# A change to a kernel

A Trainium2 kernel in raw Bass. Each change is traced through the code before it is run; then its result is given, and at the end why.

## The inputs

The reference program's inputs, by name, type and shape:

~~~text
x: float32 [8, 128, 256]
ctx_2048: float32 [8, 128, 256]
L0_attn_norm_w: float32 [256]
L0_attn_wq: float32 [2048, 256]
L0_attn_wk: float32 [2048, 256]
L0_attn_wv: float32 [2048, 256]
L0_attn_wo: float32 [256, 2048]
L0_attn_qA: float32 [16, 256]
L0_attn_qB: float32 [2048, 16]
L0_attn_kA: float32 [16, 256]
L0_attn_kB: float32 [2048, 16]
L0_attn_vA: float32 [16, 256]
L0_attn_vB: float32 [2048, 16]
L0_attn_oA: float32 [16, 2048]
L0_attn_oB: float32 [256, 16]
L0_xattn_time_decay: float32 [256]
L0_xattn_time_first: float32 [256]
L0_ffn_gate_cp: float32 [2033]
L0_ffn_up_cp: float32 [2033]
L0_ffn_down_cp: float32 [2033]
~~~

## The kernel

This version passes the check below. Parts that the changes do not touch are left out, as marked.

~~~python
from contextlib import ExitStack
import concourse.bass as bass
from concourse import mybir
F32 = mybir.dt.float32
F32R = mybir.dt.float32r
BF16 = mybir.dt.bfloat16
I32 = mybir.dt.int32
ALU = mybir.AluOpType
ACT = mybir.ActivationFunctionType
AX = mybir.AxisListType
P = 128
B, T, D = 8, 128, 256
H, DH = 16, 128
RANK = 16
WINDOW = 64
INTER = 1024
PAIRS = H // 2
GROUPS = 2
GB = B // GROUPS
GT = GB * T
DC = D // P
UNITS = PAIRS * GROUPS * 2
IB = INTER // P
# ... lines 24 to 26 left out
LN_EPS = 1e-5
LORA_SCALE = 1.0 / RANK
NO_STATE = -1e38
FORGET = -2e38
MASKED = -3e38
RING = 4
BLK_Q0, BLK_K0, BLK_LV = 0, 1, 2
BLK_Q1, BLK_K1, BLK_V0 = 3, 4, 5
BLK_Q2, BLK_K2, BLK_LWO, BLK_GEN = 7, 8, 9, 10
BLK_LQK0, BLK_Q3, BLK_K3, BLK_V1, BLK_LQK1 = 13, 14, 15, 16, 18
PAIR_BLOCKS = 19
FIRST_BLOCKS = 6
BLK_Q = [BLK_Q0, BLK_Q1, BLK_Q2, BLK_Q3]
BLK_K = [BLK_K0, BLK_K1, BLK_K2, BLK_K3]
# ... lines 41 to 47 stand in the diff
        k -= 1
    return FIRST_BLOCKS + PAIR_BLOCKS * p + k
def mid_at(p, k):
    return FIRST_MIDS + PAIR_MIDS * p + MID[k]
def bank_user_before(p, k):
    if k >= RING:
        return block_at(p, k - RING)
    if isinstance(p, int) and p == 0:
        return [0, 4, 5, 3][k]
    return block_at(p - 1, {0: BLK_V1, 1: BLK_V1 + 1, 2: BLK_LQK1, 3: BLK_K3}[k])
def wait_for(engine, sem, count):
    if isinstance(count, int) and count <= 0:
        return
    engine.wait_ge(sem, count)
def decoder_layer(nc, x, ctx_t, small, consts, lora_a, lora_b, w_qkv, w_o, knots, spline, piece, out):
    with ExitStack() as stack:
        def sb(name, shape, dt=F32):
            return stack.enter_context(nc.sbuf_tensor(name, shape, dt))
        def ps(name):
            return stack.enter_context(nc.psum_tensor(name, [P, 512], F32))
        def sem(name):
            return stack.enter_context(nc.semaphore(name))
        x_raw = sb("x_raw", [P, B, D])
        acc = sb("acc", [P, B, D])
        xt_hi = sb("xt_hi", [P, DC, B * T], F32R)
        xt_lo = sb("xt_lo", [P, DC, B * T], F32R)
        v_t = sb("v_t", [P, DC, B * T])
        cst = sb("cst", [P, 9, P])
        sm = sb("sm", [P, 3, DC])
# ... lines 77 to 85 left out
        w_raw = sb("w_raw", [P, 3, 512])
        wo_raw = sb("wo_raw", [P, 512])
        w_sum = sb("w_sum", [P, 2, 512])
        wqk = [[sb(f"wqk{hh}_{part}", [P, 4, P], F32R) for part in ("hi", "lo")] for hh in range(2)]
        wv = [sb(f"wv_{part}", [P, DC, 2 * DH], F32R) for part in ("hi", "lo")]
        wo = [sb(f"wo_{part}", [P, 2, D], F32R) for part in ("hi", "lo")]
        straight = [sb(f"straight{n}", [P, GB, T]) for n in range(2)]
        turned = [sb(f"turned{n}", [P, GB, T]) for n in range(2)]
        q_t = [sb(f"q_t{n}", [P, GB, T]) for n in range(2)]
        k_t = [sb(f"k_t{n}", [P, GB, T]) for n in range(2)]
        v_now = [sb(f"v_now{g}", [P, GB, 2 * DH]) for g in range(GROUPS)]
        prob = [sb(f"prob{n}", [P, GB, T]) for n in range(2)]
        pt = sb("pt", [P, GB, T])
        ot_hi = sb("ot_hi", [P, GB, T], F32R)
        ot_lo = sb("ot_lo", [P, GB, T], F32R)
        inner_parts = [(sb("inner_hi", [P, GB, T], F32R), sb("inner_lo", [P, GB, T], F32R)), (ot_hi, ot_lo)]
# ... lines 102 to 107 left out
        coef = sb("coef", [96, 2, CHUNK])
        coef_hi = sb("coef_hi", [96, 2, CHUNK], F32R)
        coef_lo = sb("coef_lo", [96, 2, CHUNK], F32R)
        made = sb("made", [P, 3, CHUNK])
        fw = [[sb(f"fw{w}_{part}", [P, COLUMNS], F32R) for part in ("hi", "lo")] for w in range(3)]
        squares = sb("squares", [P, D])
        sum_sq = sb("sum_sq", [P, B])
# ... lines 115 to 141 stand in the diff
        stored = sem("stored")
        squared, rms_step, rms_ready, x_normed = sem("squared"), sem("rms_step"), sem("rms_ready"), sem("x_normed")
        half_set = sem("half_set")
        small_cast, phi_cast = sem("small_cast"), sem("phi_cast")
        la_hi_ready, la_ready = sem("la_hi_ready"), sem("la_ready")
        blk_full, blk_mid, blk_free = sem("blk_full"), sem("blk_mid"), sem("blk_free")
        lb_hi_ready, lb_ready = sem("lb_hi_ready"), sem("lb_ready")
        w_hi_ready, w_ready = sem("w_hi_ready"), sem("w_ready")
        coef_made, coef_hi_ready, coef_ready = sem("coef_made"), sem("coef_hi_ready"), sem("coef_ready")
        piece_due = sem("piece_due")
        fw_hi_ready, fw_ready = sem("fw_hi_ready"), sem("fw_ready")
        turned_ready, q_ready, k_ready = sem("turned_ready"), sem("q_ready"), sem("k_ready")
        scores_ready, max_ready, exp_ready = sem("scores_ready"), sem("max_ready"), sem("exp_ready")
        inv_ready, prob_ready = sem("inv_ready"), sem("prob_ready")
        pt_full, pt_ready = sem("pt_full"), sem("pt_ready")
        ot_full, ot_hi_ready, ot_ready = sem("ot_full"), sem("ot_hi_ready"), sem("ot_ready")
        wo_full, acc_added = sem("wo_full"), sem("acc_added")
        stats_step, stats_ready, ln_step, ln_inv_ready, ln_ready = (
            sem("stats_step"), sem("stats_ready"), sem("ln_step"), sem("ln_inv_ready"), sem("ln_ready"))
        tables_step, tables_ready = sem("tables_step"), sem("tables_ready")
# ... lines 162 to 174 stand in the diff
                return dst, made[:, w, :].rearrange("p (i h) -> p h i", h=DC)
            per = CHUNK // IB
            dst = fw[w][part][:, :].rearrange("p (i h) -> p i h", i=IB)[:, :, bass.ds(per * p, per)]
            return dst, made[:, w, :].rearrange("p (h i) -> p i h", i=IB)
        block = stack.enter_context(nc.Block())
        @block.sync
        def _(sp):
            def three_times(dst, src):
                for n in range(3):
                    ins = sp.dma_start(dst[32 * n:32 * n + 32], src)
# ... lines 185 to 233 left out
        def _(pe):
# ... lines 235 to 242 left out
            def lora_qk(p, hh, k):
                bank = bank_for(p, k)
                for m in range(2):
                    for dc in range(DC):
                        n = 2 * m + dc
                        mm = pe.matmul(bank[:, P * n:P * n + P], la[:, m, P * dc:P * dc + P],
                                       lb[:, P * hh:P * hh + P], start=True, stop=True)
                mm.then_inc(blk_full, 1)
            def lora_v(p):
                bank = bank_for(p, BLK_LV)
                for dc in range(DC):
                    mm = pe.matmul(bank[:, 256 * dc:256 * dc + 256], la[:, 2, P * dc:P * dc + P],
# ... lines 255 to 300 left out
            def turn_probs(u, par):
                wait_for(pe, prob_ready, u + 1)
                wait_for(pe, ot_ready, u)
                for b in range(GB):
                    mm = pe.transpose(to_bank[:, T * b:T * b + T], prob[par][:, b, :], ident)
                mm.then_inc(pt_full, 1)
            def probs_v(u, p, c):
# ... lines 308 to 310 left out
                for b in range(GB):
                    mm = pe.matmul(to_bank[:, T * b:T * b + T], v_now[g][:, b, DH * hh:DH * hh + DH], pt[:, b, :],
                                   start=True, stop=True)
                mm.then_inc(ot_full, 1)
            def out_project(u, p, c):
# ... lines 316 to 320 left out
                for b in range(GB):
                    o = (ot_hi[:, b, :], ot_lo[:, b, :])
                    mm = product(wo_bank[b // 2][:, 256 * (b % 2):256 * (b % 2) + 256], o,
                                 [wo[part][:, hh, :] for part in range(2)], hh == 0 and b % 2 == 0, hh == 1)
                mm.then_inc(wo_full, 1)
            def slot(s, p, c):
                static = isinstance(s, int)
                active = not static or s < UNITS
                if c == 3 and (not static or p + 1 < PAIRS):
                    lora_qk(p, 0, BLK_LQK0)
                if active:
                    project(p, c, 0)
                if not static or 0 <= s - 1 < UNITS:
                    scores(s - 1, (c + 1) % 2)
                if active:
                    project(p, c, 1)
                if not static or 0 <= s - 2 < UNITS:
                    turn_probs(s - 2, c % 2)
                if not static or 0 <= s - 3 < UNITS:
                    out_project(s - 3, p - (c < 3), (c + 1) % 4)
                if active:
                    if c == 0:
                        lora_v(p)
                    if c == 1:
                        values(p, 0)
                    if c == 2:
                        lora_o(p)
                        spline_weights(p, 0)
                        spline_weights(p, 1)
                    if c == 3:
                        values(p, 1)
                        if not static or p + 1 < PAIRS:
                            lora_qk(p, 1, BLK_LQK1)
                if not static or 0 <= s - 2 < UNITS:
                    probs_v(s - 2, p - (c < 2), (c + 2) % 4)
                if active and c == 2:
                    spline_weights(p, 2)
            pe.wait_ge(got_cst, 16)
            for n in range(4):
                dc, g = n // 2, n % 2
                for j in range(GB):
                    b = GB * g + j
                    wait_for(pe, x_normed, b + 1)
                    mm = pe.transpose(ring[n][:, T * j:T * j + T], acc[:, b, P * dc:P * dc + P], ident)
                mm.then_inc(blk_full, 1)
            pe.wait_ge(la_ready, 1)
            pe.wait_ge(lb_ready, 1)
            for hh in range(2):
                pe.wait_ge(blk_free, 2 + hh)
                for m in range(2):
                    for dc in range(DC):
                        n = 2 * m + dc
                        mm = pe.matmul(ring[1 + hh][:, P * n:P * n + P], la[:, m, P * dc:P * dc + P],
                                       lb[:, P * hh:P * hh + P], start=True, stop=True)
                mm.then_inc(blk_full, 1)
            pe.wait_ge(blk_free, 4)
            pe.wait_ge(small_cast, 2)
            pe.wait_ge(phi_cast, 1)
            for s in range(4):
                slot(s, 0, s)
# ... lines 381 to 403 stand in the diff
                        for c in range(DC):
                            mm = pe.transpose(bank[:, 256 * n + P * c:256 * n + P * c + P], y_t[c][:, b, :], ident)
                    mm.then_inc(y_full, 1)
            def x2_to_features(g):
                wait_for(pe, ln_ready, GB * (2 + g + 1))
                for c, bank in enumerate((s_bank, to_bank)):
                    for j in range(GB):
                        mm = pe.transpose(bank[:, T * j:T * j + T], x_raw[:, GB * g + j, P * c:P * c + P], ident)
# ... lines 412 to 418 stand in the diff
                    a = [part[:, b, :] for part in inner_parts[n % 2]]
                    mm = product(wo_bank[b // 2][:, 256 * (b % 2):256 * (b % 2) + 256], a,
                                 [fw[2][part][:, 256 * ib:256 * ib + 256] for part in range(2)],
                                 ib == 0 and b % 2 == 0, ib == IB - 1)
                mm.then_inc(down_full, 1)
            def ffn(g):
                cols = slice(GT * g, GT * g + GT)
                wait_for(pe, x2t_ready, DC * (g + 1))
                for ib in range(IB):
# ... lines 428 to 445 stand in the diff
            ffn(0)
            y_to_tokens(1)
            x2_to_features(1)
            ffn(1)
        @block.scalar
        def _(act):
            copy = nc.scalar.activation
            def halves(p, c, m):
                k = (BLK_Q, BLK_K)[m][c]
                s = 4 * p + c
                wait_for(act, blk_full, block_at(p, k) + 1)
                wait_for(act, (q_ready, k_ready)[m], s)
                bank = ring[k % RING]
                flat = turned[m][:, :, :].rearrange("p b t -> p (b t)")
                copy(flat[0:64, :], bank[64:128, :], ACT.Copy)
                copy(flat[64:128, :], bank[0:64, :], ACT.Copy).then_inc(blk_mid, 1)
# ... lines 462 to 467 left out
            def flat3(t):
                return t.rearrange("p a b -> p (a b)")
# ... lines 470 to 482 left out
            def high_spline(p, w):
                wait_for(act, blk_free, block_at(p, BLK_GEN + w) + 1)
                dst, src = weight_views(w, p, 0)
# ... lines 486 to 490 left out
            def slot(s, p, c):
# ... lines 492 to 538 left out
            copy(phi[:, :, :], cst[:, 6:9, :], ACT.Copy).then_inc(phi_cast, 1)
            act.wait_ge(got_la, 48)
            copy(la[:, :, :], la_raw[:, :, :], ACT.Copy, scale=LORA_SCALE).then_inc(la_hi_ready, 1)
            lora_high(0)
            act.wait_ge(got_small, 16)
            for n in range(4):
                dc, g = n // 2, n % 2
                act.wait_ge(blk_full, n + 1)
                copy(xt_hi[:, dc, GT * g:GT * g + GT], ring[n][:, :], ACT.Copy, scale=sm[:, 0, dc:dc + 1]
                     ).then_inc(blk_mid, 1)
            copy(decay[:, :], sm[:, 1, :], ACT.Exp).then_inc(decay_exp, 1)
            for hh in range(2):
                act.wait_ge(blk_full, 5 + hh)
                high_weights(hh, flat3(wqk[hh][0][:, :, :]), 5 + hh)
            for s in range(4):
                slot(s, 0, s)
# ... lines 555 to 584 stand in the diff
                    wait_for(act, gate_used, n - 1)
# ... lines 586 to 600 stand in the diff
            def flat3(t):
                return t.rearrange("p a b -> p (a b)")
            def flat(t):
                return flat3(t[:, :, :])
            def low(dst, src, high):
                return v.tensor_tensor(dst, src, high.bitcast(F32), ALU.subtract)
            def cosine(p, c, m):
# ... lines 608 to 610 left out
                v.tensor_tensor(straight[m][:, :, :], ring[k % RING][:, :].rearrange("p (b t) -> p b t", b=GB),
                                rope_cos[m].unsqueeze(1).to_broadcast([P, GB, T]), ALU.mult).then_inc(blk_free, 1)
            def sum_weights(n, parity, k, blk, raw, got, count):
                wait_for(dve, blk_full, blk + 1)
                wait_for(dve, got, count)
# ... lines 616 to 626 left out
            def add_to_acc(u, p, g):
                wait_for(dve, wo_full, u + 1)
                wait_for(dve, acc_added, 1 + 4 * p)
                for j in range(2):
                    part = acc[:, GB * g + 2 * j:GB * g + 2 * j + 2, :]
# ... lines 632 to 643 left out
            def low_spline(p, w):
                wait_for(dve, fw_hi_ready, 3 * p + w + 1)
                dst, src = weight_views(w, p, 1)
                low(dst, src, weight_views(w, p, 0)[0]).then_inc(fw_ready, 1)
            def slot(s, p, c):
# ... lines 649 to 697 left out
            for b in range(B):
                wait_for(dve, rms_ready, 1)
                v.tensor_scalar(acc[:, b, :], x_raw[:, b, :], rms_inv[:, b:b + 1], None, ALU.mult).then_inc(x_normed, 1)
# ... lines 701 to 703 left out
            for n in range(4):
                dc, g = n // 2, n % 2
                cols = slice(GT * g, GT * g + GT)
                dve.wait_ge(blk_mid, n + 1)
                v.scalar_tensor_tensor(xt_lo[:, dc, cols], ring[n][:, :], sm[:, 0, dc:dc + 1],
                                       xt_hi[:, dc, cols].bitcast(F32), ALU.mult, ALU.subtract).then_inc(blk_free, 1)
            sum_weights(0, 0, 1, 4, w_raw[:, 0, :], got_w, 16)
            sum_weights(1, 1, 2, 5, w_raw[:, 1, :], got_w, 16)
            dve.wait_ge(blk_full, 4)
            v.tensor_scalar(acc[:, :, :], x_raw[:, :, :], 2.0, None, ALU.mult).then_inc(acc_added, 1)
            for s in range(4):
                slot(s, 0, s)
# ... lines 716 to 804 stand in the diff
                v.memset(decay_tab[c][:, :, :], 0.0).then_inc(tables_step, 1)
            dve.wait_ge(tables_step, 1 + DC)
            for c in range(DC):
                v.tensor_scalar(decay_tab[c][:, :, :], decay_tab[c][:, :, :], decay[:, c:c + 1], None, ALU.add
                                ).then_inc(tables_step, 1)
            dve.wait_ge(tables_step, 1 + 2 * DC)
            for c in range(DC):
                v.memset(decay_tab[c][:, :, 0:1], FORGET).then_inc(tables_step, 1)
# ... lines 813 to 840 stand in the diff
            def flat3(t):
                return t.rearrange("p a b -> p (a b)")
            def sine(p, c, m):
                s = 4 * p + c
                wait_for(pool, blk_mid, mid_at(p, (BLK_Q, BLK_K)[m][c]) + 1)
                gp.tensor_tensor(turned[m][:, :, :], turned[m][:, :, :],
                                 rope_sin[m].unsqueeze(1).to_broadcast([P, GB, T]), ALU.mult).then_inc(turned_ready, 1)
            def low_weights(n, parity, dst, high):
                wait_for(pool, w_hi_ready, n + 1)
                gp.tensor_tensor(dst, w_sum[:, parity, :], high.bitcast(F32), ALU.subtract).then_inc(w_ready, 1)
            def slot(s, p, c):
                static = isinstance(s, int)
                active = not static or s < UNITS
                if active and c == 1:
                    wait_for(pool, got_knots, 16 * (p + 1))
                    wait_for(pool, got_tab, 48 * (p + 1))
                    wait_for(pool, coef_ready, p)
                    gp.tensor_tensor(coef[:, :, :], spline_tab[:, :, :],
                                     knot_rows[:, :].unsqueeze(1).to_broadcast([96, 2, CHUNK]), ALU.mult
                                     ).then_inc(coef_made, 1)
                if active and c == 0 and (not static or p > 0):
                    low_weights(4 * p + 1, 1, flat3(wqk[1][1][:, :, :]), flat3(wqk[1][0][:, :, :]))
                if active:
                    sine(p, c, 0)
                if c == 3 and (not static or p + 1 < PAIRS):
                    low_weights(4 * p + 4, 0, flat3(wqk[0][1][:, :, :]), flat3(wqk[0][0][:, :, :]))
                if not static or 0 <= s - 1 < UNITS:
                    par = (c + 1) % 2
                    wait_for(pool, inv_ready, s)
                    gp.tensor_tensor(prob[par][:, :, :], prob[par][:, :, :],
                                     row_inv[:, :].unsqueeze(2).to_broadcast([P, GB, T]), ALU.mult
                                     ).then_inc(prob_ready, 1)
                if active:
                    sine(p, c, 1)
                if active and c == 0:
                    low_weights(4 * p + 2, 0, flat3(wv[1][:, :, :]), flat3(wv[0][:, :, :]))
                if active and c == 1:
                    wait_for(pool, coef_hi_ready, p + 1)
                    gp.tensor_tensor(flat3(coef_lo[:, :, :]), flat3(coef[:, :, :]),
                                     flat3(coef_hi[:, :, :]).bitcast(F32), ALU.subtract).then_inc(coef_ready, 1)
                if active and c == 2:
                    low_weights(4 * p + 3, 1, flat3(wo[1][:, :, :]), flat3(wo[0][:, :, :]))
            gp.memset(half[:, :], -0.5).then_inc(half_set, 1)
            pool.wait_ge(squared, B)
            gp.tensor_scalar(mean_sq[:, :], sum_sq[:, :], 1.0 / D, RMS_EPS, ALU.mult, ALU.add).then_inc(rms_step, 1)
            pool.wait_ge(rms_step, 1)
            pool.wait_ge(half_set, 1)
            gp.tensor_tensor(rms_inv[:, :], mean_sq[:, :], half[:, :], ALU.pow).then_inc(rms_ready, 1)
            for hh in range(2):
                low_weights(hh, hh, flat3(wqk[hh][1][:, :, :]), flat3(wqk[hh][0][:, :, :]))
            pool.wait_ge(got_cst, 16)
            for s in range(4):
                slot(s, 0, s)
            with pool.Fori(1, PAIRS - 1) as pair:
                for c in range(4):
# ... lines 896 to 932 stand in the diff
    t = np.linspace(0.0, knots_n - 1.0, D * INTER, dtype=np.float64)
    interval = np.clip(np.floor(t).astype(np.int64), 0, knots_n - 2).reshape(COLUMNS, P)
    j = np.arange(COLUMNS)
    base = 127 * (j // P) + j % P - 2
    first = interval[:, 0]
    second = (interval != first[:, None]).T.astype(np.int32)
# ... lines 939 to 961 left out
def constant_tables(phi):
    import numpy as np
    half = DH // 2
# ... lines 965 to 969 left out
    scale = DH ** -0.5
# ... lines 971 to 1033 left out
~~~

## The check

Each version is built for the chip and then run in the instruction-level simulator with its race detector on. The run must end, and the outputs must be finite and agree with the reference within bounds. A version can fail by a data race, a semaphore race, a deadlock, NaN or inf, wrong values, a read of memory that it has not written, or a refusal by the build. The simulator fills memory that was never written with NaN and refuses most reads of bytes that still belong to an earlier tile.

## Change 1, to the kernel above

~~~diff
--- before.py
+++ after.py
@@ -41,7 +41,7 @@
 MID = {BLK_Q0: 0, BLK_K0: 1, BLK_Q1: 2, BLK_K1: 3, BLK_Q2: 4, BLK_K2: 5, BLK_GEN: 6, BLK_GEN + 1: 7,
        BLK_GEN + 2: 8, BLK_Q3: 9, BLK_K3: 10}
 PAIR_MIDS = 11
-WKV_DVE, WKV_POOL, WKV_ACT = 10, 6, 4
+CHUNKS = GROUPS * DC
 FIRST_MIDS = 4
 def block_at(p, k):
     if isinstance(p, int) and p == PAIRS - 1 and k > BLK_LQK0:
@@ -115,27 +115,30 @@
         mean_sq = sb("mean_sq", [P, B])
         rms_inv = sb("rms_inv", [P, B])
         half = sb("half", [P, B])
-        stats = sb("stats", [P, GB, 6])
-        mean_var = sb("mean_var", [P, GB, 2])
-        var_eps = sb("var_eps", [P, GB])
-        ln_inv = sb("ln_inv", [P, GB])
+        stats = sb("stats", [P, 2, GB, 6])
+        mean_var = sb("mean_var", [P, 2, GB, 2])
+        var_eps = sb("var_eps", [P, 2, GB])
+        ln_inv = sb("ln_inv", [P, 2, GB])
         decay = sb("decay", [P, DC])
         decay_tab = [sb(f"decay_tab{c}", [P, GB, T + 1]) for c in range(DC)]
         scan_bufs = sb("scan_bufs", [P, 7, GB * (T + 1)])
         k_ext, top, keep, add_k, add_v, aa, bb = [
             scan_bufs[:, n, :].rearrange("p (b t) -> p b t", b=GB) for n in range(7)]
         la_raw = scan_bufs[0:96, 0:2, :].rearrange("p a n -> p (a n)")[:, 0:4 * D].rearrange("p (k n) -> p k n", k=4)
-        peak, e_old, e_new = q_t[0], q_t[1], k_t[0]
+        raw_part = [w_raw[:, n, :].rearrange("p (b t) -> p b t", b=GB) for n in range(3)]
+        peak, e_old, e_new = [q_t[0], raw_part[0]], [q_t[1], raw_part[1]], [k_t[0], raw_part[2]]
         y_t = [k_t[1], straight[0]]
         den_inv = straight[1]
         num = turned[0]
         den = turned[1]
+        new_v = pt
         gated = [prob[0], prob[1]]
         th = [v_now[0][:, 0:2, :], v_now[0][:, 2:4, :]]
         ring = [ps(f"ring{n}") for n in range(RING)]
         s_bank = ps("s_bank")
         to_bank = ps("to_bank")
         wo_bank = [ps(f"wo_bank{n}") for n in range(2)]
+        x1_bank = [[ring[0], ring[1]], [s_bank, to_bank]]
         got_x, got_small, got_cst, got_la = sem("got_x"), sem("got_small"), sem("got_cst"), sem("got_la")
         got_lb, got_w, got_wo = sem("got_lb"), sem("got_w"), sem("got_wo")
         got_knots, got_tab, got_second, got_v = sem("got_knots"), sem("got_tab"), sem("got_second"), sem("got_v")
@@ -162,13 +165,19 @@
         exts_set = sem("exts_set")
         decay_exp = sem("decay_exp")
         x1t_full, k_copied = sem("x1t_full"), sem("k_copied")
-        wkv_dve, wkv_pool, wkv_act = sem("wkv_dve"), sem("wkv_pool"), sem("wkv_act")
+        top_ready, peak_ready, aa_ready, bb_ready = sem("top_ready"), sem("peak_ready"), sem("aa_ready"), sem("bb_ready")
+        e_old_arg, e_new_arg, keep_arg, add_k_arg = sem("e_old_arg"), sem("e_new_arg"), sem("keep_arg"), sem("add_k_arg")
+        e_old_ready, e_new_ready, keep_ready, add_k_ready, add_v_ready = (
+            sem("e_old_ready"), sem("e_new_ready"), sem("keep_ready"), sem("add_k_ready"), sem("add_v_ready"))
+        den_old_ready, num_old_ready, new_v_ready = sem("den_old_ready"), sem("num_old_ready"), sem("new_v_ready")
+        den_ready, den_inv_ready, num_ready, y_ready = (
+            sem("den_ready"), sem("den_inv_ready"), sem("num_ready"), sem("y_ready"))
         y_full, y_added = sem("y_full"), sem("y_added")
         x2t_full, x2t_hi, x2t_ready = sem("x2t_full"), sem("x2t_hi"), sem("x2t_ready")
         gate_full, up_full, tanh_ready = sem("gate_full"), sem("up_full"), sem("tanh_ready")
         gate_used, up_used = sem("gate_used"), sem("up_used")
-        inter_hi, inter_ready, down_full, down_added = (
-            sem("inter_hi"), sem("inter_ready"), sem("down_full"), sem("down_added"))
+        inner_hi_ready, inner_ready, down_full, down_added = (
+            sem("inner_hi_ready"), sem("inner_ready"), sem("down_full"), sem("down_added"))
         def weight_views(w, p, part):
             if w < 2:
                 dst = fw[w][part][:, bass.ds(CHUNK * p, CHUNK)].rearrange("p (h i) -> p h i", h=DC)
@@ -381,23 +390,24 @@
             with pe.Fori(1, PAIRS - 1) as pair:
                 for c in range(4):
                     slot(4 * pair + c, pair, c)
-            for s in range(UNITS - 4, UNITS + 3):
+            for s in range(UNITS - 4, UNITS + 2):
                 slot(s, s // 4, s % 4)
             def x1_to_channels(g):
                 wait_for(pe, ln_ready, GB * (g + 1))
-                wait_for(pe, blk_free, block_at(PAIRS - 1, BLK_V1 + 1) + 1)
+                if g == 0:
+                    wait_for(pe, blk_free, block_at(PAIRS - 1, BLK_V1 + 1) + 1)
+                else:
+                    wait_for(pe, x2t_ready, DC)
                 for c in range(DC):
                     for j in range(GB):
-                        mm = pe.transpose(ring[2 * g + c][:, T * j:T * j + T],
+                        mm = pe.transpose(x1_bank[g][c][:, T * j:T * j + T],
                                           x_raw[:, GB * g + j, P * c:P * c + P], ident)
                     mm.then_inc(x1t_full, 1)
             def y_to_tokens(g):
-                wait_for(pe, wkv_dve, WKV_DVE * DC * (g + 1))
+                wait_for(pe, y_ready, DC * (g + 1))
                 if g == 0:
                     wait_for(pe, exp_ready, UNITS)
                     wait_for(pe, ot_ready, UNITS)
-                else:
-                    wait_for(pe, x2t_ready, DC * g)
                 for j, bank in enumerate((s_bank, to_bank)):
                     for n in range(2):
                         b = 2 * j + n
@@ -412,7 +422,7 @@
                     mm.then_inc(x2t_full, 1)
             def down(g, ib):
                 n = IB * g + ib
-                wait_for(pe, inter_ready, n + 1)
+                wait_for(pe, inner_ready, n + 1)
                 if ib == 0:
                     wait_for(pe, acc_added if g == 0 else down_added, 1 + 4 * PAIRS if g == 0 else 2 * g)
                 for b in range(GB):
@@ -428,18 +438,20 @@
                     n = IB * g + ib
                     for w, full, used in ((0, gate_full, gate_used), (1, up_full, up_used)):
                         wait_for(pe, used, n - 1)
-                        if n < 2:
-                            wait_for(pe, k_copied, DC * GROUPS)
+                        if n == 0:
+                            wait_for(pe, k_copied, DC)
                         for hb in range(DC):
                             at = 256 * ib + P * hb
                             mm = product(ring[2 * (n % 2) + w][:, :], [fw[w][part][:, at:at + P] for part in range(2)],
                                          (xt_hi[:, hb, cols], xt_lo[:, hb, cols]), hb == 0, hb == DC - 1)
                         mm.then_inc(full, 1)
+                    if n == 0:
+                        x1_to_channels(1)
                     if ib > 0:
                         down(g, ib - 1)
                 down(g, IB - 1)
             x1_to_channels(0)
-            x1_to_channels(1)
+            slot(UNITS + 2, PAIRS, 2)
             y_to_tokens(0)
             x2_to_features(0)
             wait_for(pe, fw_ready, 3 * PAIRS)
@@ -555,30 +567,37 @@
             with act.Fori(1, PAIRS - 1) as pair:
                 for c in range(4):
                     slot(4 * pair + c, pair, c)
-            for s in range(UNITS - 4, UNITS + 3):
+            for s in range(UNITS - 4, UNITS + 2):
                 slot(s, s // 4, s % 4)
-            def wkv(g, c):
-                n = DC * g + c
+            def copy_k(n):
+                g, c = n // DC, n % DC
                 wait_for(act, x1t_full, n + 1)
                 wait_for(act, exts_set, 4)
-                wait_for(act, wkv_dve, WKV_DVE * n)
-                wait_for(act, wkv_pool, WKV_POOL * n)
-                copy(k_ext[:, :, 1:], ring[n][:, :].rearrange("p (b t) -> p b t", b=GB), ACT.Copy).then_inc(k_copied, 1)
-                for buf, engine_sem, count in ((e_old[:, :, :], wkv_pool, WKV_POOL * n + 1),
-                                               (e_new[:, :, :], wkv_dve, WKV_DVE * n + 3),
-                                               (add_k[:, :, 1:], wkv_pool, WKV_POOL * n + 2),
-                                               (keep[:, :, 1:], wkv_dve, WKV_DVE * n + 4)):
-                    wait_for(act, engine_sem, count)
-                    copy(buf, buf, ACT.Exp).then_inc(wkv_act, 1)
+                wait_for(act, e_new_arg, n)
+                wait_for(act, add_k_arg, n)
+                copy(k_ext[:, :, 1:], x1_bank[g][c][:, :].rearrange("p (b t) -> p b t", b=GB), ACT.Copy
+                     ).then_inc(k_copied, 1)
+            def exponential(n, buf, argument, ready):
+                wait_for(act, argument, n + 1)
+                copy(buf, buf, ACT.Exp).then_inc(ready, 1)
+            def exp_keep(n):
+                exponential(n, keep[:, :, 1:], keep_arg, keep_ready)
+            def exp_add_k(n):
+                exponential(n, add_k[:, :, 1:], add_k_arg, add_k_ready)
+            def exp_old(n):
+                exponential(n, e_old[n % 2][:, :, :], e_old_arg, e_old_ready)
+            def exp_new(n):
+                exponential(n, e_new[n % 2][:, :, :], e_new_arg, e_new_ready)
             def x2_high(g):
                 for c, bank in enumerate((s_bank, to_bank)):
                     wait_for(act, x2t_full, DC * g + c + 1)
                     copy(xt_hi[:, c, GT * g:GT * g + GT], bank[:, :], ACT.Copy).then_inc(x2t_hi, 1)
-            def ffn(g):
+            def ffn(g, between):
                 def high(n):
                     wait_for(act, up_used, n + 1)
                     wait_for(act, down_full, n - 1)
-                    copy(flat3(inner_parts[n % 2][0][:, :, :]), flat3(gated[n % 2][:, :, :]), ACT.Copy, scale=0.5).then_inc(inter_hi, 1)
+                    copy(flat3(inner_parts[n % 2][0][:, :, :]), flat3(gated[n % 2][:, :, :]), ACT.Copy
+                         ).then_inc(inner_hi_ready, 1)
                 for ib in range(IB):
                     n = IB * g + ib
                     wait_for(act, gate_full, n + 1)
@@ -586,15 +605,24 @@
                     copy(flat3(th[n % 2]), ring[2 * (n % 2)][:, :], ACT.Tanh, scale=0.5).then_inc(tanh_ready, 1)
                     if ib:
                         high(n - 1)
+                    for step, chunk in between[ib]:
+                        step(chunk)
                 high(IB * g + IB - 1)
-            wkv(0, 0)
-            wkv(0, 1)
+            copy_k(0)
+            exp_old(0)
+            exp_keep(0)
+            exp_add_k(0)
+            exp_new(0)
+            copy_k(1)
+            exp_old(1)
+            exp_keep(1)
+            exp_add_k(1)
+            exp_new(1)
             x2_high(0)
-            wkv(1, 0)
-            wkv(1, 1)
-            ffn(0)
+            ffn(0, [[], [(copy_k, 2)], [(exp_old, 2), (exp_keep, 2)], [(exp_add_k, 2), (exp_new, 2)], [(copy_k, 3)],
+                    [(exp_old, 3), (exp_keep, 3)], [(exp_add_k, 3), (exp_new, 3)], []])
             x2_high(1)
-            ffn(1)
+            ffn(1, [[]] * IB)
         @block.vector
         def _(dve):
             v = nc.vector
@@ -716,89 +744,6 @@
             with dve.Fori(1, PAIRS - 1) as pair:
                 for c in range(4):
                     slot(4 * pair + c, pair, c)
-            for s in range(UNITS - 4, UNITS + 3):
-                slot(s, s // 4, s % 4)
-            def layer_norm(n, g, src):
-                for j in range(GB):
-                    b = GB * g + j
-                    wait_for(dve, ln_ready, GB * n)
-                    v.bn_stats(stats[:, j, :], src[:, b, :]).then_inc(stats_step, 1)
-                for j in range(GB):
-                    wait_for(dve, stats_step, GB * n + j + 1)
-                    v.bn_aggr(mean_var[:, j, :], stats[:, j, :]).then_inc(stats_ready, 1)
-                wait_for(dve, ln_inv_ready, n + 1)
-                wait_for(dve, stats_ready, GB * n + GB)
-                for j in range(GB):
-                    b = GB * g + j
-                    v.tensor_scalar(x_raw[:, b, :], src[:, b, :], mean_var[:, j, 0:1], ln_inv[:, j:j + 1],
-                                    ALU.subtract, ALU.mult).then_inc(ln_ready, 1)
-            def wkv(g, c):
-                n = DC * g + c
-                done = WKV_DVE * n
-                decay_c, first_c = decay[:, c:c + 1], sm[:, 2, c:c + 1]
-                k_now = k_ext[:, :, 1:]
-                before, now = top[:, :, 0:T], top[:, :, 1:]
-                wait_for(dve, k_copied, n + 1)
-                wait_for(dve, wkv_dve, done)
-                wait_for(dve, wkv_pool, WKV_POOL * n)
-                v.tensor_tensor_scan(flat(top), flat(decay_tab[c]), flat(k_ext), NO_STATE, ALU.add, ALU.max
-                                     ).then_inc(wkv_dve, 1)
-                dve.wait_ge(wkv_dve, done + 1)
-                v.scalar_tensor_tensor(peak[:, :, :], k_now, first_c, before, ALU.add, ALU.max).then_inc(wkv_dve, 1)
-                dve.wait_ge(wkv_dve, done + 2)
-                v.scalar_tensor_tensor(e_new[:, :, :], k_now, first_c, peak[:, :, :], ALU.add, ALU.subtract
-                                       ).then_inc(wkv_dve, 1)
-                v.scalar_tensor_tensor(keep[:, :, 1:], before, decay_c, now, ALU.add, ALU.subtract
-                                       ).then_inc(wkv_dve, 1)
-                dve.wait_ge(wkv_act, WKV_ACT * n + 4)
-                v.tensor_tensor_scan(flat(bb), flat(keep), flat(add_k), 0.0, ALU.mult, ALU.add).then_inc(wkv_dve, 1)
-                dve.wait_ge(wkv_pool, WKV_POOL * n + 3)
-                v.tensor_tensor_scan(flat(aa), flat(keep), flat(add_v), 0.0, ALU.mult, ALU.add).then_inc(wkv_dve, 1)
-                dve.wait_ge(wkv_pool, WKV_POOL * n + 4)
-                v.tensor_tensor(den[:, :, :], den[:, :, :], e_new[:, :, :], ALU.add).then_inc(wkv_dve, 1)
-                dve.wait_ge(wkv_dve, done + 7)
-                v.reciprocal(den_inv[:, :, :], den[:, :, :]).then_inc(wkv_dve, 1)
-                dve.wait_ge(wkv_pool, WKV_POOL * n + 6)
-                v.tensor_tensor(num[:, :, :], num[:, :, :], peak[:, :, :], ALU.add).then_inc(wkv_dve, 1)
-                dve.wait_ge(wkv_dve, done + 9)
-                wait_for(dve, y_full, 2 * g)
-                v.tensor_tensor(y_t[c][:, :, :], num[:, :, :], den_inv[:, :, :], ALU.mult).then_inc(wkv_dve, 1)
-            def add_y(g):
-                for j, bank in enumerate((s_bank, to_bank)):
-                    part = flat3(x_raw[:, GB * g + 2 * j:GB * g + 2 * j + 2, :])
-                    wait_for(dve, y_full, 2 * g + j + 1)
-                    v.tensor_tensor(part, bank[:, :], part, ALU.add).then_inc(y_added, 1)
-                dve.wait_ge(y_added, 2 * g + 2)
-            def x2_low(g):
-                for c, bank in enumerate((s_bank, to_bank)):
-                    cols = slice(GT * g, GT * g + GT)
-                    wait_for(dve, x2t_hi, DC * g + c + 1)
-                    low(xt_lo[:, c, cols], bank[:, :], xt_hi[:, c, cols]).then_inc(x2t_ready, 1)
-            def ffn(g):
-                def low_half(n):
-                    wait_for(dve, inter_hi, n + 1)
-                    hi, lo = inner_parts[n % 2]
-                    v.scalar_tensor_tensor(flat(lo), flat(gated[n % 2]), 0.5, flat(hi).bitcast(F32),
-                                           ALU.mult, ALU.subtract).then_inc(inter_ready, 1)
-                for ib in range(IB):
-                    n = IB * g + ib
-                    wait_for(dve, tanh_ready, n + 1)
-                    wait_for(dve, inter_ready, n - 1)
-                    v.scalar_tensor_tensor(flat(gated[n % 2]), flat3(th[n % 2]), 1.0, ring[2 * (n % 2)][:, :],
-                                           ALU.add, ALU.mult).then_inc(gate_used, 1)
-                    if ib:
-                        low_half(n - 1)
-                    wait_for(dve, gate_used, n + 1)
-                    wait_for(dve, up_full, n + 1)
-                    v.tensor_tensor(flat(gated[n % 2]), ring[2 * (n % 2) + 1][:, :], flat(gated[n % 2]), ALU.mult
-                                    ).then_inc(up_used, 1)
-                low_half(IB * g + IB - 1)
-            def add_down(g):
-                wait_for(dve, down_full, IB * (g + 1))
-                for j in range(2):
-                    part = flat3(x_raw[:, GB * g + 2 * j:GB * g + 2 * j + 2, :])
-                    v.tensor_tensor(part, wo_bank[j][:, :], part, ALU.add).then_inc(down_added, 1)
-                dve.wait_ge(down_added, 2 * g + 2)
             dve.wait_ge(decay_exp, 1)
             v.tensor_scalar(decay[:, :], decay[:, :], -1.0, None, ALU.mult).then_inc(tables_step, 1)
             for c in range(DC):
@@ -813,28 +758,165 @@
             v.memset(k_ext[:, :, 0:1], NO_STATE).then_inc(exts_set, 1)
             for t in (keep, add_k, add_v):
                 v.memset(t[:, :, 0:1], 0.0).then_inc(exts_set, 1)
+            for s in range(UNITS - 4, UNITS + 1):
+                slot(s, s // 4, s % 4)
+            def norm_stats(n, g, src):
+                half_at = n % 2
+                wait_for(dve, ln_ready, GB * (n - 1))
+                for j in range(GB):
+                    v.bn_stats(stats[:, half_at, j, :], src[:, GB * g + j, :]).then_inc(stats_step, 1)
+                for j in range(GB):
+                    wait_for(dve, stats_step, GB * n + j + 1)
+                    v.bn_aggr(mean_var[:, half_at, j, :], stats[:, half_at, j, :]).then_inc(stats_ready, 1)
+            def norm_apply(n, g, src):
+                half_at = n % 2
+                wait_for(dve, ln_inv_ready, n + 1)
+                wait_for(dve, stats_ready, GB * n + GB)
+                for j in range(GB):
+                    b = GB * g + j
+                    v.tensor_scalar(x_raw[:, b, :], src[:, b, :], mean_var[:, half_at, j, 0:1],
+                                    ln_inv[:, half_at, j:j + 1], ALU.subtract, ALU.mult).then_inc(ln_ready, 1)
+            def scan_top(n):
+                wait_for(dve, k_copied, n + 1)
+                wait_for(dve, keep_arg, n)
+                wait_for(dve, e_old_arg, n)
+                wait_for(dve, add_k_arg, n)
+                v.tensor_tensor_scan(flat(top), flat(decay_tab[n % DC]), flat(k_ext), NO_STATE, ALU.add, ALU.max
+                                     ).then_inc(top_ready, 1)
+            def make_peak(n):
+                c = n % DC
+                wait_for(dve, top_ready, n + 1)
+                wait_for(dve, e_old_arg, n - 1)
+                wait_for(dve, e_new_arg, n - 1)
+                v.scalar_tensor_tensor(peak[n % 2][:, :, :], k_ext[:, :, 1:], sm[:, 2, c:c + 1], top[:, :, 0:T],
+                                       ALU.add, ALU.max).then_inc(peak_ready, 1)
+            def arg_new(n):
+                c = n % DC
+                wait_for(dve, peak_ready, n + 1)
+                wait_for(dve, new_v_ready, n - 1)
+                wait_for(dve, den_ready, n - 1)
+                v.scalar_tensor_tensor(e_new[n % 2][:, :, :], k_ext[:, :, 1:], sm[:, 2, c:c + 1],
+                                       peak[n % 2][:, :, :], ALU.add, ALU.subtract).then_inc(e_new_arg, 1)
+            def arg_keep(n):
+                c = n % DC
+                wait_for(dve, top_ready, n + 1)
+                wait_for(dve, aa_ready, n)
+                wait_for(dve, bb_ready, n)
+                v.scalar_tensor_tensor(keep[:, :, 1:], top[:, :, 0:T], decay[:, c:c + 1], top[:, :, 1:],
+                                       ALU.add, ALU.subtract).then_inc(keep_arg, 1)
+            def scan_bb(n):
+                wait_for(dve, keep_ready, n + 1)
+                wait_for(dve, add_k_ready, n + 1)
+                wait_for(dve, den_old_ready, n)
+                v.tensor_tensor_scan(flat(bb), flat(keep), flat(add_k), 0.0, ALU.mult, ALU.add).then_inc(bb_ready, 1)
+            def scan_aa(n):
+                wait_for(dve, keep_ready, n + 1)
+                wait_for(dve, add_v_ready, n + 1)
+                wait_for(dve, num_old_ready, n)
+                v.tensor_tensor_scan(flat(aa), flat(keep), flat(add_v), 0.0, ALU.mult, ALU.add).then_inc(aa_ready, 1)
+            def add_den(n):
+                wait_for(dve, den_old_ready, n + 1)
+                wait_for(dve, e_new_ready, n + 1)
+                v.tensor_tensor(den[:, :, :], den[:, :, :], e_new[n % 2][:, :, :], ALU.add).then_inc(den_ready, 1)
+            def invert_den(n):
+                wait_for(dve, den_ready, n + 1)
+                wait_for(dve, y_ready, n)
+                v.reciprocal(den_inv[:, :, :], den[:, :, :]).then_inc(den_inv_ready, 1)
+            def add_num(n):
+                wait_for(dve, num_old_ready, n + 1)
+                wait_for(dve, new_v_ready, n + 1)
+                v.tensor_tensor(num[:, :, :], num[:, :, :], new_v[:, :, :], ALU.add).then_inc(num_ready, 1)
+            def make_y(n):
+                g, c = n // DC, n % DC
+                wait_for(dve, num_ready, n + 1)
+                wait_for(dve, den_inv_ready, n + 1)
+                wait_for(dve, y_full, 2 * g)
+                v.tensor_tensor(y_t[c][:, :, :], num[:, :, :], den_inv[:, :, :], ALU.mult).then_inc(y_ready, 1)
+            def add_y(g):
+                for j, bank in enumerate((s_bank, to_bank)):
+                    part = flat3(x_raw[:, GB * g + 2 * j:GB * g + 2 * j + 2, :])
+                    wait_for(dve, y_full, 2 * g + j + 1)
+                    v.tensor_tensor(part, bank[:, :], part, ALU.add).then_inc(y_added, 1)
+                dve.wait_ge(y_added, 2 * g + 2)
+            def x2_low(g):
+                for c, bank in enumerate((s_bank, to_bank)):
+                    cols = slice(GT * g, GT * g + GT)
+                    wait_for(dve, x2t_hi, DC * g + c + 1)
+                    low(xt_lo[:, c, cols], bank[:, :], xt_hi[:, c, cols]).then_inc(x2t_ready, 1)
+            def ffn(g, between):
+                for ib in range(IB):
+                    n = IB * g + ib
+                    wait_for(dve, tanh_ready, n + 1)
+                    wait_for(dve, inner_ready, n - 1)
+                    v.scalar_tensor_tensor(flat(gated[n % 2]), flat3(th[n % 2]), 1.0, ring[2 * (n % 2)][:, :],
+                                           ALU.add, ALU.mult).then_inc(gate_used, 1)
+                    if between[ib]:
+                        step, chunk = between[ib][0]
+                        step(chunk)
+                    wait_for(dve, gate_used, n + 1)
+                    wait_for(dve, up_full, n + 1)
+                    v.tensor_tensor(flat(gated[n % 2]), ring[2 * (n % 2) + 1][:, :], flat(gated[n % 2]), ALU.mult
+                                    ).then_inc(up_used, 1)
+                    for step, chunk in between[ib][1:]:
+                        step(chunk)
+            def add_down(g):
+                wait_for(dve, down_full, IB * (g + 1))
+                for j in range(2):
+                    part = flat3(x_raw[:, GB * g + 2 * j:GB * g + 2 * j + 2, :])
+                    v.scalar_tensor_tensor(part, wo_bank[j][:, :], 0.5, part, ALU.mult, ALU.add
+                                           ).then_inc(down_added, 1)
+                dve.wait_ge(down_added, 2 * g + 2)
+            dve.wait_ge(acc_added, 1 + 4 * (PAIRS - 1) + 2)
+            norm_stats(0, 0, acc)
+            norm_apply(0, 0, acc)
+            slot(UNITS + 1, PAIRS, 1)
             dve.wait_ge(tables_step, 1 + 3 * DC)
             dve.wait_ge(exts_set, 4)
-            for g in range(GROUPS):
-                dve.wait_ge(acc_added, 1 + 4 * (PAIRS - 1) + 2 * g + 2)
-                layer_norm(g, g, acc)
             dve.wait_ge(got_v, 16)
-            wkv(0, 0)
-            wkv(0, 1)
+            scan_top(0)
+            make_peak(0)
+            arg_new(0)
+            arg_keep(0)
+            slot(UNITS + 2, PAIRS, 2)
+            scan_bb(0)
+            scan_top(1)
+            scan_aa(0)
+            make_peak(1)
+            arg_new(1)
+            arg_keep(1)
+            add_den(0)
+            invert_den(0)
+            add_num(0)
+            make_y(0)
+            scan_bb(1)
+            scan_aa(1)
+            add_den(1)
+            invert_den(1)
+            add_num(1)
+            make_y(1)
+            dve.wait_ge(acc_added, 1 + 4 * PAIRS)
+            norm_stats(1, 1, acc)
             add_y(0)
-            layer_norm(2, 0, x_raw)
+            norm_stats(2, 0, x_raw)
+            norm_apply(1, 1, acc)
+            norm_apply(2, 0, x_raw)
             x2_low(0)
-            wkv(1, 0)
-            wkv(1, 1)
-            ffn(0)
+            ffn(0, [[], [(scan_top, 2), (make_peak, 2), (arg_new, 2), (arg_keep, 2)],
+                    [(scan_bb, 2)], [(scan_aa, 2), (add_den, 2), (scan_top, 3), (make_peak, 3)],
+                    [(invert_den, 2), (add_num, 2), (make_y, 2), (arg_new, 3), (arg_keep, 3)],
+                    [(scan_bb, 3), (scan_aa, 3)], [(add_den, 3), (invert_den, 3)],
+                    [(add_num, 3), (make_y, 3)]])
             add_y(1)
-            layer_norm(3, 1, x_raw)
+            norm_stats(3, 1, x_raw)
+            norm_apply(3, 1, x_raw)
             x2_low(1)
             add_down(0)
-            layer_norm(4, 0, x_raw)
-            ffn(1)
+            norm_stats(4, 0, x_raw)
+            norm_apply(4, 0, x_raw)
+            ffn(1, [[]] * IB)
             add_down(1)
-            layer_norm(5, 1, x_raw)
+            norm_stats(5, 1, x_raw)
+            norm_apply(5, 1, x_raw)
         @block.gpsimd
         def _(pool):
             gp = nc.gpsimd
@@ -896,37 +978,81 @@
                     slot(4 * pair + c, pair, c)
             for s in range(UNITS - 4, UNITS + 3):
                 slot(s, s // 4, s % 4)
-            def layer_norm(n):
+            def norm_inverse(n):
+                half_at = n % 2
                 wait_for(pool, stats_ready, GB * (n + 1))
-                gp.tensor_scalar(var_eps[:, :], mean_var[:, :, 1], LN_EPS, None, ALU.add).then_inc(ln_step, 1)
+                wait_for(pool, ln_ready, GB * (n - 1))
+                gp.tensor_scalar(var_eps[:, half_at, :], mean_var[:, half_at, :, 1], LN_EPS, None, ALU.add
+                                 ).then_inc(ln_step, 1)
                 wait_for(pool, ln_step, n + 1)
-                wait_for(pool, ln_ready, GB * n)
-                gp.tensor_tensor(ln_inv[:, :], var_eps[:, :], half[:, 0:GB], ALU.pow).then_inc(ln_inv_ready, 1)
-            def wkv(g, c):
-                n = DC * g + c
-                v_now = v_t[:, c, GT * g:GT * g + GT].rearrange("p (b t) -> p b t", b=GB)
-                before, now = top[:, :, 0:T], top[:, :, 1:]
-                pool.wait_ge(wkv_dve, WKV_DVE * n + 2)
-                gp.tensor_tensor(e_old[:, :, :], before, peak[:, :, :], ALU.subtract).then_inc(wkv_pool, 1)
-                gp.tensor_tensor(add_k[:, :, 1:], k_ext[:, :, 1:], now, ALU.subtract).then_inc(wkv_pool, 1)
-                pool.wait_ge(wkv_act, WKV_ACT * n + 3)
-                gp.tensor_tensor(add_v[:, :, 1:], add_k[:, :, 1:], v_now, ALU.mult).then_inc(wkv_pool, 1)
-                pool.wait_ge(wkv_dve, WKV_DVE * n + 5)
-                gp.tensor_tensor(den[:, :, :], e_old[:, :, :], bb[:, :, 0:T], ALU.mult).then_inc(wkv_pool, 1)
-                gp.tensor_tensor(peak[:, :, :], e_new[:, :, :], v_now, ALU.mult).then_inc(wkv_pool, 1)
-                pool.wait_ge(wkv_dve, WKV_DVE * n + 6)
-                gp.tensor_tensor(num[:, :, :], e_old[:, :, :], aa[:, :, 0:T], ALU.mult).then_inc(wkv_pool, 1)
+                gp.tensor_tensor(ln_inv[:, half_at, :], var_eps[:, half_at, :], half[:, 0:GB], ALU.pow
+                                 ).then_inc(ln_inv_ready, 1)
+            def v_part(n):
+                g, c = n // DC, n % DC
+                return v_t[:, c, GT * g:GT * g + GT].rearrange("p (b t) -> p b t", b=GB)
+            def arg_old(n):
+                wait_for(pool, peak_ready, n + 1)
+                wait_for(pool, den_old_ready, n - 1)
+                wait_for(pool, num_old_ready, n - 1)
+                gp.tensor_tensor(e_old[n % 2][:, :, :], top[:, :, 0:T], peak[n % 2][:, :, :], ALU.subtract
+                                 ).then_inc(e_old_arg, 1)
+            def arg_add_k(n):
+                wait_for(pool, top_ready, n + 1)
+                wait_for(pool, add_v_ready, n)
+                wait_for(pool, bb_ready, n)
+                gp.tensor_tensor(add_k[:, :, 1:], k_ext[:, :, 1:], top[:, :, 1:], ALU.subtract).then_inc(add_k_arg, 1)
+            def make_add_v(n):
+                wait_for(pool, add_k_ready, n + 1)
+                wait_for(pool, aa_ready, n)
+                gp.tensor_tensor(add_v[:, :, 1:], add_k[:, :, 1:], v_part(n), ALU.mult).then_inc(add_v_ready, 1)
+            def old_den(n):
+                wait_for(pool, bb_ready, n + 1)
+                wait_for(pool, e_old_ready, n + 1)
+                wait_for(pool, den_inv_ready, n)
+                gp.tensor_tensor(den[:, :, :], e_old[n % 2][:, :, :], bb[:, :, 0:T], ALU.mult
+                                 ).then_inc(den_old_ready, 1)
+            def old_num(n):
+                wait_for(pool, aa_ready, n + 1)
+                wait_for(pool, e_old_ready, n + 1)
+                wait_for(pool, y_ready, n)
+                gp.tensor_tensor(num[:, :, :], e_old[n % 2][:, :, :], aa[:, :, 0:T], ALU.mult
+                                 ).then_inc(num_old_ready, 1)
+            def make_new_v(n):
+                wait_for(pool, e_new_ready, n + 1)
+                wait_for(pool, num_ready, n)
+                gp.tensor_tensor(new_v[:, :, :], e_new[n % 2][:, :, :], v_part(n), ALU.mult).then_inc(new_v_ready, 1)
+            def ffn(g, between):
+                for ib in range(IB):
+                    n = IB * g + ib
+                    for step, chunk in between[ib]:
+                        step(chunk)
+                    wait_for(pool, inner_hi_ready, n + 1)
+                    hi, lo = inner_parts[n % 2]
+                    gp.tensor_tensor(lo[:, :, :], gated[n % 2][:, :, :], hi[:, :, :].bitcast(F32), ALU.subtract
+                                     ).then_inc(inner_ready, 1)
             pool.wait_ge(got_v, 16)
-            layer_norm(0)
-            layer_norm(1)
-            wkv(0, 0)
-            wkv(0, 1)
-            layer_norm(2)
-            wkv(1, 0)
-            wkv(1, 1)
-            layer_norm(3)
-            layer_norm(4)
-            layer_norm(5)
+            norm_inverse(0)
+            arg_old(0)
+            arg_add_k(0)
+            make_add_v(0)
+            old_den(0)
+            arg_old(1)
+            arg_add_k(1)
+            old_num(0)
+            make_new_v(0)
+            make_add_v(1)
+            old_den(1)
+            old_num(1)
+            make_new_v(1)
+            norm_inverse(1)
+            norm_inverse(2)
+            ffn(0, [[], [], [(arg_old, 2), (arg_add_k, 2)], [(make_add_v, 2), (old_den, 2)],
+                    [(old_num, 2), (make_new_v, 2), (arg_old, 3)],
+                    [(arg_add_k, 3), (make_add_v, 3)], [(old_den, 3), (old_num, 3)], [(make_new_v, 3)]])
+            norm_inverse(3)
+            norm_inverse(4)
+            ffn(1, [[]] * IB)
+            norm_inverse(5)
 def spline_tables():
     import numpy as np
     knots_n = max(16, int(INTER * D / 128.9))
~~~

### Trace

1. Hunks in order.
- Constants: WKV counts go, `CHUNKS` added.
- Buffers: `stats`, `mean_var`, `var_eps`, `ln_inv` doubled; odd-chunk `peak`, `e_old`, `e_new` alias `w_raw`; `new_v = pt`; `x1_bank` is ring[0..1] for group 0, `s_bank`/`to_bank` for group 1.
- Semaphores: three removed, seventeen added, two renamed.
- PE: slot 34 moves after `x1_to_channels(0)`; `x1_to_channels(1)` moves into `ffn` at n == 0; `y_to_tokens` loses `x2t_ready`; `k_copied` wait shrinks.
- ACT: slot 34 dropped; `wkv` split; steps interleaved in `ffn(0)`; scale 0.5 removed.
- DVE: table setup now precedes slot 28; `wkv` and `layer_norm` split; 0.5 moved to `add_down`.
- Pool: `wkv` split; the low half of `inner` moves here.

2. Semaphore count. The skill overview gives 256 per core; the printed names total about 75. No refusal follows from that number. Pool's new operands (`gated`, `hi`, `lo`, `w_raw`, `pt`) are all SBUF.

3. Does `ln_ready` still count in the order PE expects? DVE order: `norm_apply(0)` gives 4, `norm_apply(1)` 8, `norm_apply(2)` 12, `norm_apply(3)` 16, then 20, 24. `x1_to_channels(g)` needs 4, 8; `x2_to_features(g)` needs 12, 16. All come from one engine in the same numbering, so the counts match. Pool runs `norm_inverse(1)`, `(2)` needing `stats_ready` 8, 12, given by `norm_stats(1)`, `norm_stats(2)` before `norm_apply(1)`. No cycle there.

4. `add_y(0)` reads `x_raw` group 0, written by `norm_apply(0)`. Chain: `ln_ready` 4, PE transposes, `k_copied`, `scan_top(0)`. Ordered. `norm_stats(2, 0, x_raw)` follows `dve.wait_ge(y_added, 2)`.

5. Tail slots. DVE runs slots 28..32, then waits `acc_added >= 1 + 28 + 2 = 31`. Total is 33 = 1 + 4·8, over 32 units, so two increments per group per pair. Group 0's last units are u = 28, 29; PE's `out_project(s - 3)` for u = 29 is in slot 32. DVE's slot body is left out, so whether the add for u = 29 falls in slot 32 cannot be read; the old range ending at slot 34 = 31 + 3 fits the same offset. ACT's slot body is also left out, so what slot 34 did there is unseen.

6. PE slot 34: `slot(34, 8, 2)` is static, inactive; only `0 <= 31 < 32` holds, so `out_project(31, 7, 3)` runs, the same arguments as before (34 // 4 = 8, 34 % 4 = 2). DVE's `slot(UNITS + 2, ...)` comes after `arg_keep(0)`, which needs nothing from PE later than `x1_to_channels(0)`, issued before it on PE. No deadlock.

7. Is `pt` free when Pool writes `new_v`? `probs_v(31)` reads `pt` in PE slot 33, then `x1_to_channels(0)` increments `x1t_full`. The tensor page states matmuls complete in program order. Chain: `x1t_full`, `k_copied`, `top_ready`, `peak_ready`, `e_new_arg`, `e_new_ready`, `make_new_v(0)`. Closed through that chain. `q_t`, `k_t`, and `w_raw` (last summed by DVE in pair 7, before `ln_ready` 4) are covered by the same chain.

8. `ot_lo` written by Pool at n = 1, `ot_hi` by ACT: `out_project(31)` precedes the gate matmuls on PE, and `high(1)` follows `gate_full`. Ordered.

9. Early table setup. `v.memset(k_ext[:, :, 0:1], ...)` and the `keep` memset overlap `la_raw` (`scan_bufs[0:96, 0:2]`), read by ACT at the start into `la`. DVE's `sum_weights(0, ...)` waits `blk_full` 5, which follows `la_ready`. The read is long finished by pair 6.

10. Chunk 0/1 interleave on DVE. `scan_top(1)` overwrites `top` and waits `keep_arg` 1, `e_old_arg` 1 (implies `make_peak(0)` done), `add_k_arg` 1: all readers of `top`. `copy_k(1)` overwrites `k_ext` after `e_new_arg` 1 and `add_k_arg` 1; `scan_top(0)` and `make_peak(0)` are upstream of those. `arg_keep(1)` waits `aa_ready` 1, `bb_ready` 1. `arg_add_k(1)` waits `add_v_ready` 1, `bb_ready` 1. `scan_bb(1)` waits `den_old_ready` 1; `scan_aa(1)` `num_old_ready` 1. `old_den(1)` waits `den_inv_ready` 1; `old_num(1)` `y_ready` 1; `make_new_v(1)` `num_ready` 1. Each overwrite has its readers named.

11. Deadlock in that interleave? ACT: `exp_new(0)`, `copy_k(1)` need no DVE step from `scan_bb(0)` on. DVE `scan_top(1)` needs `k_copied` 2: available. Pool `old_den(0)` needs `bb_ready` 1, then `arg_old(1)` needs `peak_ready` 2; DVE's `scan_aa(0)` needs `add_v_ready` 1, given earlier. `add_den(0)` has `den_old_ready` 1; `add_num(0)` needs `old_num(0)`, `make_new_v(0)`, reached after `arg_add_k(1)`. It all proceeds.

12. Banks in `ffn(0)`. n = 0 writes ring[0], ring[1] after `k_copied` 2. ring[2], ring[3] at n = 1 were freed by the `blk_free` wait. `x1_to_channels(1)` writes `s_bank`, `to_bank` after `x2t_ready` 2, from `x2_low(0)`, itself after `x2t_hi`. Closed. ACT reads them in `copy_k(2)`, `copy_k(3)`; `y_to_tokens(1)` overwrites them after `y_ready` 4, downstream of both copies, and `add_y(0)` and `x2_low(0)` are upstream too. `x2_to_features(1)` waits `ln_ready` 16, after `add_y(1)`.

13. Deadlock in `ffn(0)`? ACT trip ib: tanh(ib), high(ib−1), steps. Pool trip ib: steps, low(ib) needing high(ib), issued in ACT trip ib+1. DVE trip ib needs tanh(ib), low(ib−2).
- DVE 1: `scan_top(2)` sits before up(1), needs `copy_k(2)` in ACT 1 after high(0): fine.
- ACT 2: high(1), `exp_old(2)` needs Pool 2's `arg_old(2)`, after low(1), needing high(1): issued. DVE 2: `scan_bb(2)` sits before up(2) and needs `add_k_ready` 3. `exp_add_k(2)` is in ACT trip 3, after `high(2)`.
- `high(2)` has `wait_for(act, up_used, n + 1)` = 3, given by up(2) on DVE.

14. Placement check. On DVE, `between[2] = [(scan_bb, 2)]`; `step, chunk = between[ib][0]` runs it after the gate instruction and before the `up_used` instruction of n = 2. `scan_bb(2)` waits `add_k_ready >= 3`. On ACT the list is index 0 `[]`, 1 `copy_k 2`, 2 `exp_old, exp_keep`, 3 `exp_add_k, exp_new`. In trip 3 the order is tanh(3), `if ib: high(n - 1)` = `high(2)`, then the steps. `up_used` stands at 2 (n = 0, 1) and its only incrementer is DVE's `tensor_tensor` behind `scan_bb(2)`. `add_k_ready` stands at 2 (chunks 0, 1) and its only incrementer is `exp_add_k`. ACT also stops earlier or equally: tanh(3) needs `gate_full` 4 and `gate_used` 2, both reachable, so ACT blocks at `high(2)`. DVE waits for ACT, ACT waits for DVE. The cycle holds on every schedule.

15. Remaining places. Later trips are never reached. The 0.5 move is linear: `down` sums unscaled parts and `add_down` halves the bank. `make_peak(2)` and `arg_new(2)` wait on the parity readers at n − 1 = 1, which is chunk 0, the right user.

16. Weighing. No race appears in the printed lines before the point of step 14; the unseen tail slots (step 5) leave a small chance of an earlier one, and a hang there would carry the same letter. The cycle `scan_bb(2)` → `exp_add_k(2)` → `high(2)` → `up_used` 3 → `scan_bb(2)` is certain. The forecast is a deadlock in `ffn(0)` at ib = 2.

Verdict before the run: it deadlocks (chance of passing: 2 in 100).

### Result

The version deadlocked.

~~~text
DeadlockException: Deadlock detected!
simulate(): machine quiescent with 41 timeline(s) still parked — deadlock:
  core 0 I-1221: parked on SemWait { wait: SyncWait { sync_type: semaphore, id: 191, ant_name: Some("inner_ready"), wait_mode: sem_ge_imm, wait_value: Some(3), wait_reg: None }, receive_overhead_ns: 29 }
  core 0 I-1239: parked on Devi
~~~

## Trying a fix

Step 14 found it: `inner_ready` 3 is `down(0, 2)` on PE, starved because `high(2)` never runs. Chunk 3 repeats the slip: `scan_bb(3)` before up 5 needs `exp_add_k(3)`, behind `high(5)`. Each scan moves one DVE trip later, after the multiply `high` needs.

~~~diff
--- before.py
+++ after.py
@@ -903,7 +903,7 @@
             x2_low(0)
             ffn(0, [[], [(scan_top, 2), (make_peak, 2), (arg_new, 2), (arg_keep, 2)],
-                    [(scan_bb, 2)], [(scan_aa, 2), (add_den, 2), (scan_top, 3), (make_peak, 3)],
+                    [], [(scan_bb, 2), (scan_aa, 2), (add_den, 2), (scan_top, 3), (make_peak, 3)],
                     [(invert_den, 2), (add_num, 2), (make_y, 2), (arg_new, 3), (arg_keep, 3)],
-                    [(scan_bb, 3), (scan_aa, 3)], [(add_den, 3), (invert_den, 3)],
+                    [], [(scan_bb, 3), (scan_aa, 3), (add_den, 3), (invert_den, 3)],
                     [(add_num, 3), (make_y, 3)]])
             add_y(1)
~~~

`high(2)` and `high(5)` now find `up_used` 3 and 6 before DVE waits for the exponentials. Traced onward, Pool's `old_den` and `old_num`, ACT's `copy_k(3)` and DVE's `add_num(3)` find their counts. Each chunk keeps its step order and its waits, so no buffer gains an unguarded reader. What remains is a race or a wrong value that the hang hid, in `ffn(0)` or after it, or a wrong value in the left-out tail slots. Chance of passing: 84 in 100.

The patched version passed the check.

The pass confirms that `ffn(0)` no longer deadlocks once both scans are moved; it was not run on a chip. The patch cures the fault and adds no wait. `scan_bb(2)` and `scan_bb(3)` leave trips 2 and 5 and stand between gate and up of trips 3 and 6, where `high(2)` and `high(5)` no longer need an increment behind them. With them `scan_aa(2)` moves from before to after the up multiply of trip 3, `scan_aa(3)` moves from trip 5 to trip 6, and `add_den(3)` moves from before to after the up multiply of trip 6. The chunk 2 move was not run without the chunk 3 move, so the chunk 3 cycle rests on the code. No further printed place needs mending.

## Why change 1 failed

The rule follows from in-order issue and is read from the code: a `wait_ge` holds everything behind it on its engine, so an increment placed behind a wait cannot help to meet that wait.

Before the change, `ffn` carried no WKV step. On ACT and DVE the `wkv` calls for both groups stood ahead of `ffn(0)`, and Pool had no `ffn`. So no WKV wait stood between the gate and up instructions on DVE, and no WKV exponential stood behind a wait for `up_used` on ACT.

A chip would hang too (not run): the Trainium skill, "Debugging Trainium Hangs", names unsatisfiable semaphore waits as a cause of hangs.

The trace in hindsight. The forecast of the trace was right, by the right cause. Steps 13 and 14 decided it. Step 15 dismissed the later trips as unreached and so did not examine chunk 3, where the same order recurs in trips 5 and 6.

Step 2 has a false count. "the printed names total about 75": they total 94, which is 11 + 45 + 38. The conclusion stands, since the kernel built and ran with 94 of the 256 on the core, of which some are reserved. Step 1's "seventeen added" is false: 4 + 4 + 5 + 3 + 4 = 20. Step 9 is false in saying that the `keep` memset overlaps `la_raw`: `scan_bufs[0:96, 0:2, :]` covers `k_ext` and `top`, while `keep` is index 2; the overlap with `k_ext` and the conclusion stand.

Step 5 rested on the left-out DVE and ACT slot bodies. The patched version keeps the moved tail slots and passed, so under the check they neither hang nor race.

To carry over. When steps of one pipeline are interleaved into another loop across engines in raw Bass, take each inserted wait, find the trip and position of its incrementer, and check that nothing ahead of that incrementer waits, directly or through other engines, on an increment issued behind the inserted wait.
